# A change to a kernel

A Trainium2 kernel in raw Bass. Each change is traced through the code before it is run; then its result is given, and at the end why.

## The inputs

From the reference program:

~~~python
kernel_name = 'mk_flamingo_gated_d1_seqx_r8_4d8fa7'
~~~

The reference program's inputs, by name, type and shape:

~~~text
x: float32 [16, 256, 128]
ctx_1024: float32 [16, 1601, 128]
mask_BxS2_bf1: bool [16, 1601]
g_xattn: float32 [1]
g_ffn: float32 [1]
L0_xattn_Wq: float32 [128, 1024]
L0_xattn_Wk: float32 [128, 256]
L0_xattn_Wv: float32 [128, 256]
L0_xattn_Wo: float32 [1024, 128]
L0_xattn_rel_pos_bias: float32 [16, 384]
L0_ffn_gate_w: float32 [8, 128]
L0_ffn_w1: float32 [8, 128, 512]
L0_ffn_b1: float32 [8, 512]
L0_ffn_w2: float32 [8, 512, 128]
L0_ffn_b2: float32 [8, 128]
~~~

## The kernel

This version passes the check below. Parts that the changes do not touch are left out, as marked.

~~~python
import concourse.bass as bass
from concourse import mybir
from contextlib import ExitStack
B, M, S2, DM = 16, 256, 1601, 128
H, HKV, D = 16, 4, 64
G = H // HKV
QT = M // 128
KT = (S2 + 127) // 128
KP = KT * 128
UNITS = B * HKV
UC = G * M
MAXREL = 384
NEAR = 5
WIN = (NEAR - 1) * 128 + M
SUM_UNIT = 2.0 ** -6
ERING = 4
NE, HID, TOPC = 8, 512, 2
# ... lines 18 to 23 stand in the diff
PA = G * QT * NCH
PA_STEPS = [2, 2, 2, 2, 3, 3, 3, 3, 1, 3, 3, 3, 2]
assert sum(PA_STEPS) == PA and len(PA_STEPS) == KT
PA_FROM = [sum(PA_STEPS[:t]) for t in range(KT + 1)]
KV_ROUNDS = [(r, min(4, KT - r)) for r in range(0, KT, 4)]
KTR = [(0, 7), (7, KT - 7)]
class Unit:
    def __init__(self, reg, c):
        self.reg, self.c = reg, c
        self.g = c % HKV
    def at(self, d):
        return Unit(self.reg, self.c + d)
    def count(self, k, off=0):
        c = k * self.c + off
        return c if self.reg is None else self.reg * (HKV * k) + c
    def batch(self, k=1, off=0):
        c = k * (self.c // HKV) + off
        return c if self.reg is None else self.reg * k + c
    def is_at_most(self, last):
        return self.reg is not None or self.c <= last
    def is_at_least(self, first):
        return self.reg is not None or self.c >= first
def flamingo_block(nc, x, ctxT, mask, g_x, g_f, wq, wkv, wo2, bias_f, bias_far, gateT, w1, b1T, w2, b2,
                   rope_k, rope_q, ident_in, zero_dram, out):
    F32, F16 = mybir.dt.float32, mybir.dt.float16
    ALU = mybir.AluOpType
    ACT = mybir.ActivationFunctionType
    AX = mybir.AxisListType
    ds = bass.ds
    mb_dram = nc.dram_tensor("mask_bias", [B, KP], F16, kind="Internal").ap()
    ctx = ExitStack()
    with ctx:
# ... lines 56 to 61 left out
        X = sb("X", [128, TT, DM])
        WB = sb("WB", [128, H, WIN])
        K1 = sb("K1", [128, HKV, KP], F16)
        K2 = sb("K2", [128, HKV, KP], F16)
        Q1 = sb("Q1", [128, HKV, UC], F16)
        Q2 = sb("Q2", [128, HKV, UC], F16)
        V = sb("V", [128, HKV, KT, D])
        E = sb("E", [128, ERING, UC])
        esum = sb("esum", [128, 2, UC])
        ctx_sb = sb("ctx_sb", [128, KP])
        kr = sb("kr", [128, KT, D])
# ... lines 73 to 87 left out
        xn = sb("xn", [128, TG, DM])
        xnT = sb("xnT", [128, M])
        ident = sb("ident", [128, 128])
# ... lines 91 to 103 left out
        stats = sb("stats", [128, TT, 6])
        mv = sb("mv", [128, TT, 2])
        std = sb("std", [128, TT])
        rstd = sb("rstd", [128, TT])
        nmr = sb("nmr", [128, TT])
        gx = sb("gx", [128, 2])
        tg_ = sb("tg_", [128, 2])
        gate_sb = sb("gate_sb", [128, NE])
        b1_sb = sb("b1_sb", [128, NE * HC])
        iota_r = sb("iota_r", [128, NE])
        r1 = sb("r1", [128, TT])
        r2 = sb("r2", [128, TT])
        r3 = sb("r3", [128, TT])
        onorm = oraw
        Vf = V[:, :, :, :].rearrange("p g t d -> p (g t d)")
        onerow = Vf[0:1, 0:KP // 2].bitcast(F16)
        bigrow = Vf[0:1, KP // 2:KP // 2 + UC // 2].bitcast(F16)
        mask_u8 = Vf[0:B, 1400:1400 + (S2 + 3) // 4].bitcast(mybir.dt.uint8)[:, 0:S2]
        lg, pr, ga, gb, wsel = (Vf[:, i * TT * NE:(i + 1) * TT * NE].rearrange("p (t e) -> p t e", e=NE)
                                for i in range(5))
        b2_sb = Vf[:, 2048:2048 + NE * DM].rearrange("p (e d) -> p e d", e=NE)
# ... lines 125 to 150 stand in the diff
        block = ctx.enter_context(nc.Block())
        N_CONST = 11
        @block.sync
        def _(sp):
            sp.dma_start(X[:, :, :], x.rearrange("b (q p) d -> p (b q) d", p=128)).then_inc(s["x_in"], 16)
            sp.dma_start(mask_u8[:, :], mask).then_inc(s["x_in"], 16)
            for dst, src in ((ident[:, :], ident_in), (wkv_sb[:, :, :], wkv), (wq_sb[:, :], wq),
# ... lines 158 to 161 left out
                sp.dma_start(dst, src).then_inc(s["const_in"], 16)
            sp.wait_ge(s["init_pool"], 1)
            sp.dma_start(ctx_sb[:, 0:S2], ctxT[0, :, :]).then_inc(s["ctx_in"], 16)
            sp.dma_start(WB[:, :, :], bass.AP(tensor=bias_f.tensor, offset=bias_f.offset,
                                              ap=[[1, 128], [bias_f.shape[1], H], [1, WIN]])).then_inc(s["bias_in"], 16)
            sp.wait_ge(s["init_pool"], 5)
            for g in range(HKV):
                sp.dma_start(K1[D:D + 1, g, :], onerow[:, :]).then_inc(s["rows_in"], 16)
                sp.dma_start(Q1[D + 1:D + 2, g, :], bigrow[:, :]).then_inc(s["rows_in"], 16)
# ... lines 171 to 175 left out
            def max_row(A):
                sp.wait_ge(s["mT_sb"], A.count(1, 1))
                sp.dma_start(Q1[D:D + 1, A.g, :].rearrange("o (a b) -> o a b", b=128), mT[:, :])\
                  .then_inc(s["mrow_in"], 16)
            def unit(u):
                if u.g == 1 and u.is_at_most(UNITS - 4):
                    sp.wait_ge(s["kv_ps"], u.count(4, 4 * 3))
                    sp.dma_start(ctx_sb[:, 0:S2], ctxT[ds(u.batch(1, 1), 1), :, :].rearrange("o d k -> (o d) k"))\
                      .then_inc(s["ctx_in"], 16)
                if u.is_at_most(UNITS - 4):
                    mask_row(u.at(3))
                if u.is_at_most(UNITS - 2):
                    max_row(u.at(1))
            sp.wait_ge(s["mb_up"], 3)
            sp.dma_start(mb_dram, mb16[:, :]).then_inc(s["mb_out"], 16)
            sp.wait_ge(s["mb_out"], 16)
            for P in range(3):
                mask_row(Unit(None, P))
            max_row(Unit(None, 0))
            unit(Unit(None, 0))
# ... lines 196 to 208 stand in the diff
                             X[:, ds(t * TG, TG), :]).then_inc(s["out_done"], 16)
            sp.wait_ge(s["out_done"], 16 * (TT // TG))
        def mask_rope(e, bt):
            m = maskT[:, ds(bt, 1), :].rearrange("p o t -> p (o t)").unsqueeze(2).broadcast_to([128, KT, 2 * D])
            return e.tensor_tensor(rkm[:, :, :, :].rearrange("p t a d -> p t (a d)"),
                                   rk[:, :, :, :].rearrange("p t a d -> p t (a d)"), m, ALU.mult)
        @block.gpsimd
        def _(pool):
            pool.memset(ctx_sb[:, S2:KP], 0.0).then_inc(s["init_pool"], 1)
# ... lines 218 to 221 left out
            def add(u, t):
# ... lines 223 to 232 left out
                else:
                    pool.wait_ge(s["sum_up"], u.count(KT - 1, t - 1))
                    pool.tensor_tensor(acc, acc, E[:, n % ERING, :], ALU.add).then_inc(s["sum_up"], 1)
            def k_low(P, r):
                t0, n = KTR[r]
                pool.wait_ge(s["kh_up"], P.count(2, r + 1))
                pool.tensor_tensor(khl[:, t0:t0 + n, D:2 * D], kr[:, t0:t0 + n, :], khl[:, t0:t0 + n, 0:D],
                                   ALU.subtract).then_inc(s["kl_up"], 1)
            def unit(u):
                for t in range(KT):
                    add(u, t)
                    if t in (7, 9) and u.is_at_most(UNITS - 4):
                        k_low(u.at(3), t // 2 - 3)
                    if t == 0 and u.g == 1 and u.is_at_most(UNITS - 4):
                        pool.wait_ge(s["k_rope"], u.count(16, 48))
                        mask_rope(pool, u.batch(1, 1)).then_inc(s["rkm_up"], 1)
            for P in range(3):
                for r in range(2):
                    k_low(Unit(None, P), r)
            unit(Unit(None, 0))
            with pool.Fori(0, B - 1) as b:
                for i in range(1, HKV + 1):
# ... lines 255 to 260 stand in the diff
            act.activation(std[:, :], std[:, :], ACT.Sqrt).then_inc(s["std_up"], 1)
            act.wait_ge(s["const_in"], 16 * N_CONST)
            act.activation(tg_[:, :], gx[:, :], ACT.Tanh).then_inc(s["tanh_up"], 1)
            act.preload_act_table_set("natural_log_exp_and_others")
            def normalise(bt, n):
                if n is not None:
                    act.wait_ge(s["xt_ps"], n)
                for q in range(QT):
                    last = act.activation(xn[:, q, :], X[:, ds(bt * QT + q, 1), :].rearrange("p o d -> p (o d)"),
                                          ACT.Identity, bias=nmr[:, ds(bt * QT + q, 1)],
                                          scale=rstd[:, ds(bt * QT + q, 1)])
                last.then_inc(s["xn_up"], 1)
            def xt_out(n):
                act.wait_ge(s["xt_ps"], n)
                act.activation(xnT[:, :], mp[:, 0:M], ACT.Copy).then_inc(s["xnT_sb"], 1)
            def kv(P, r):
                t0, n = KV_ROUNDS[r]
                act.wait_ge(s["k_rope"], P.count(16, 4 * r + 3))
                if r == 0 and not P.is_at_least(1):
                    act.wait_ge(s["rows_in"], 16 * 2 * HKV)
# ... lines 281 to 335 left out
            def den(u):
                act.wait_ge(s["den_ps"], u.count(1, 1))
                if u.is_at_least(1):
                    act.wait_ge(s["on_up"], u.count(1))
                act.activation(rden[:, :], mp[:, :], ACT.Ln, scale=SUM_UNIT).then_inc(s["rden_up"], 1)
                act.wait_ge(s["rden_up"], u.count(2, 1))
                act.activation(rden[:, :], rden[:, :], ACT.Exp, scale=-1.0).then_inc(s["rden_up"], 1)
            def unit(u):
                P = u.at(3)
                prep = u.is_at_most(UNITS - 4)
                for t in range(KT):
                    if t == KT - 1:
                        o_out(u)
                    next_x = t == 0 and u.g == 1 and prep
                    if next_x:
                        normalise(u.batch(1, 1), u.batch(1, 1))
                    if t + 1 < KT:
                        exp(u, t + 1)
                    elif u.is_at_most(UNITS - 2):
                        exp(u.at(1), 0)
                    if next_x:
                        xt_out(u.batch(1, 2))
                    if t == 1 and u.is_at_least(1):
                        den(u.at(-1))
# ... lines 360 to 365 stand in the diff
            for P in range(3):
                for r in range(8):
                    prep_round(Unit(None, P), r)
            exp(Unit(None, 0), 0)
            unit(Unit(None, 0))
            with act.Fori(0, B - 1) as b:
                for i in range(1, HKV + 1):
# ... lines 373 to 398 stand in the diff
            pe.wait_ge(s["ident_up"], 1)
            pe.wait_ge(s["init_dve"], 1)
            pe.wait_ge(s["mask_f_up"], 2)
            for t in range(KT):
                last = pe.transpose(mp[:, t * B:(t + 1) * B], mask_f[:, t * 128:(t + 1) * 128], ident[0:B, 0:B])
            last.then_inc(s["mask_ps"], 1)
            pe.wait_ge(s["mask_sb"], 1)
            pe.wait_ge(s["any_up"], 2)
            pe.matmul(mp[:, 0:B], ones[0:B, :], diag16[:, :], start=True, stop=True).then_inc(s["any_ps"], 1)
            pe.wait_ge(s["any_sb"], 1)
            def xt(b_sem):
                pe.wait_ge(s["xn_up"], b_sem)
                for q in range(QT):
                    last = pe.transpose(mp[:, q * 128:(q + 1) * 128], xn[:, q, :], ident[:, :])
                last.then_inc(s["xt_ps"], 1)
            def kv(P, r):
# ... lines 415 to 420 left out
                for j in range(n):
                    last = pe.matmul(mp_kv[:, j, :], ctx_sb[:, (t0 + j) * 128:(t0 + j + 1) * 128],
                                     wkv_sb[:, P.g, :], start=True, stop=True)
                last.then_inc(s["kv_ps"], 1)
            def q_proj(P):
# ... lines 426 to 428 left out
                for q in range(QT):
                    last = pe.matmul(mp[:, q * 256:(q + 1) * 256], xnT[:, q * 128:(q + 1) * 128],
                                     wq_sb[:, P.g * G * D:(P.g + 1) * G * D], start=True, stop=True)
                last.then_inc(s["q_ps"], 1)
            def k_turn(P, r):
# ... lines 434 to 441 left out
                for j in range(n):
                    last = pe.transpose(mp16[:, j * 128:(j + 1) * 128], khl[:, t0 + j, :], ident16[:, :])
                last.then_inc(s["kt_ps"], 1)
            def q_turn(P):
# ... lines 446 to 449 left out
                for j in range(G):
                    for q in range(QT):
                        c = (j * QT + q) * 128
                        last = pe.transpose(mp16[:, c:c + 128], qhl[:, q, j, :], ident16[:, :])
# ... lines 454 to 475 left out
            def scores(u, t, hf):
# ... lines 477 to 485 left out
                last = pe.matmul(stp[n % 2][:, cols], K2[:, u.g, t * 128:(t + 1) * 128], Q2[:, u.g, cols],
# ... lines 487 to 491 left out
            def pv(u, t):
# ... lines 493 to 496 left out
                for hf in range(2):
                    last = pe.matmul(op[hf * 64:hf * 64 + 64, :], V[:, u.g, t, :],
                                     E[:, n % ERING, hf * 512:hf * 512 + 512], start=(t == 0), stop=(t == KT - 1))
                last.then_inc(s["pv_ps"], 1)
            def den(u):
                pe.wait_ge(s["sum_up"], u.count(KT - 1, KT - 1))
                for hf in range(2):
                    last = pe.matmul(mp[hf * 64:hf * 64 + 64, :], ones[:, 0:64],
                                     esum[:, u.g % 2, hf * 512:hf * 512 + 512], start=True, stop=True)
                last.then_inc(s["den_ps"], 1)
            def out_proj(u):
                pe.wait_ge(s["on_up"], u.count(1, 1))
                for q in range(QT):
                    for hh in range(2):
                        last = pe.matmul(mp[:, q * 128:(q + 1) * 128],
                                         onorm[:, hh * 256 + q * 128:hh * 256 + (q + 1) * 128],
                                         wo_sb[:, u.g * 2 + hh, :], start=(hh == 0), stop=(hh == 1))
                last.then_inc(s["wo_ps"], 1)
# ... lines 515 to 523 left out
            def unit(u):
                P, A = u.at(3), u.at(2)
                prep, passa = u.is_at_most(UNITS - 4), u.is_at_most(UNITS - 3)
                for t in range(KT):
# ... lines 528 to 548 left out
                    if t == 2 and u.is_at_most(UNITS - 2):
                        if u.is_at_least(1):
                            pe.wait_ge(s["rden_up"], u.count(2, -1))
# ... lines 552 to 554 left out
                    if t == 3 and u.is_at_least(1):
                        if u.is_at_most(UNITS - 2):
                            pe.wait_ge(s["mT_sb"], u.count(1, 2))
                        else:
                            pe.wait_ge(s["rden_up"], u.count(2, -1))
                        out_proj(u.at(-1))
                    if prep:
                        if t == 4:
                            if u.is_at_least(1):
                                pe.wait_ge(s["y_up"], u.count(1))
                            else:
                                pe.wait_ge(s["mT_sb"], 2)
# ... lines 567 to 572 stand in the diff
                for r in range(8):
                    if P:
                        for i in range(4 * r, 4 * r + 4):
                            chunk(Unit(None, P - 1), i)
                    if r == 0 and P == 1:
                        turned(1)
# ... lines 579 to 584 left out
            scores(Unit(None, 0), 0, 0)
            scores(Unit(None, 0), 0, 1)
            unit(Unit(None, 0))
            with pe.Fori(0, B - 1) as b:
                for i in range(1, HKV + 1):
                    unit(Unit(b, i))
            for i in range(UNITS - 3, UNITS):
# ... lines 592 to 654 stand in the diff
            dve.wait_ge(s["const_in"], 16 * N_CONST)
            dve.tensor_copy(ident16[:, :], ident[:, :]).then_inc(s["ident_up"], 1)
            dve.wait_ge(s["any_up"], 1)
            dve.tensor_scalar(diag16[:, :], ident[0:B, 0:B], any16[:, 0:1], None, ALU.mult).then_inc(s["any_up"], 1)
            dve.wait_ge(s["mb_up"], 2)
            dve.tensor_scalar(mb16[:, 0:S2], mask_t[:, 0:S2], any16[:, 0:1], None, ALU.mult).then_inc(s["mb_up"], 1)
            dve.wait_ge(s["mask_ps"], 1)
            dve.tensor_copy(maskT[:, :, :].rearrange("p b t -> p t b"),
                            mp[:, 0:KT * B].rearrange("p (t b) -> p t b", t=KT)).then_inc(s["mask_sb"], 1)
            dve.wait_ge(s["any_ps"], 1)
            dve.tensor_copy(anyb[:, :], mp[:, 0:B]).then_inc(s["any_sb"], 1)
            dve.wait_ge(s["std_up"], 1)
            dve.reciprocal(rstd[:, :], std[:, :]).then_inc(s["rstd_up"], 1)
            dve.wait_ge(s["rstd_up"], TT + 1)
# ... lines 669 to 751 left out
            def bias(u, t):
# ... lines 753 to 766 left out
            def den(u):
                dve.wait_ge(s["rden_up"], u.count(2, 2))
                dve.wait_ge(s["o_sb"], u.count(1, 1))
                dve.tensor_tensor(onorm[:, :], oraw[:, :], rden[:, :], ALU.mult).then_inc(s["on_up"], 1)
            def residual(u):
                dve.wait_ge(s["wo_ps"], u.count(1, 1))
                if u.is_at_least(1):
                    dve.wait_ge(s["y_up"], u.count(1))
                xs = X[:, ds(u.batch(QT), QT), :].rearrange("p q d -> p (q d)")
                dve.scalar_tensor_tensor(xs, mp[:, 0:M], tg_[:, 0:1], xs, ALU.mult, ALU.add).then_inc(s["y_up"], 1)
            def unit(u):
                P, A = u.at(3), u.at(2)
                prep, passa = u.is_at_most(UNITS - 4), u.is_at_most(UNITS - 3)
                for t in range(KT):
                    first = min(2, PA_STEPS[t])
                    follows = u.is_at_most(UNITS - 2)
                    for i in range(first):
                        if passa:
                            chunk(A, PA_FROM[t] + i)
                        if t == KT - 1 and i == 0 and follows:
                            bias_first(u.at(1), 0)
                    if t + 1 < NEAR:
                        bias(u, t + 1)
                    if t == KT - 1 and follows:
                        bias_first(u.at(1), 1)
                    if t == 0 and u.is_at_least(1) and follows:
                        minus_max(u.at(1))
                    if t == 2 and u.is_at_least(1):
                        den(u.at(-1))
                    if passa:
                        for i in range(PA_FROM[t] + first, PA_FROM[t + 1]):
                            chunk(A, i)
                    if t == 2 and u.is_at_most(UNITS - 2):
                        m_out(u.at(1))
                    if t == 3 and u.is_at_least(1):
                        residual(u.at(-1))
                    if prep:
                        if 4 <= t < 12:
# ... lines 805 to 810 stand in the diff
                dve.tensor_scalar(WB[:, h, :], WB[:, h, :], far[:, h:h + 1], None, ALU.subtract)\
                   .then_inc(s["bias_up"], 1)
            dve.wait_ge(s["bias_up"], H)
            dve.wait_ge(s["any_sb"], 1)
            dve.wait_ge(s["tanh_up"], 1)
            dve.tensor_scalar(tg_[:, 0:1], tg_[:, 0:1], SUM_UNIT, None, ALU.mult).then_inc(s["tanh_up"], 1)
            dve.wait_ge(s["tanh_up"], 2)
            for P in range(3):
# ... lines 819 to 826 left out
                if P == 1:
                    m_out(Unit(None, 0))
            bias_first(Unit(None, 0), 0)
            bias_first(Unit(None, 0), 1)
            unit(Unit(None, 0))
            with dve.Fori(0, B - 1) as b:
                for i in range(1, HKV + 1):
# ... lines 834 to 919 stand in the diff
    def table(pos, scale):
        f = np.repeat(np.outer(pos.astype(np.float32), inv), 2, axis=-1)
        cos, sin = np.cos(f), np.sin(f)
        sin[:, :D // 2] *= -1
        return (np.stack([cos, sin], 1) * np.float32(scale)).astype(np.float32)
    rk = table(np.arange(KP), 1.0).reshape(KT, 128, 2, D).transpose(1, 0, 2, 3)
    rq = table(M - 1 - np.arange(M), D ** -0.5).reshape(QT, 128, 2, D).transpose(1, 0, 2, 3)
    return np.ascontiguousarray(rk), np.ascontiguousarray(rq), np.eye(128, dtype=np.float32)
def kernel(x, ctx_1024, mask_BxS2_bf1, g_xattn, g_ffn, L0_xattn_Wq, L0_xattn_Wk, L0_xattn_Wv, L0_xattn_Wo,
# ... lines 929 to 935 left out
    wk, wv, wo, bias = a(L0_xattn_Wk), a(L0_xattn_Wv), a(L0_xattn_Wo), a(L0_xattn_rel_pos_bias)
# ... lines 937 to 955 left out
~~~

## The check

Each version is built for the chip and then run in the instruction-level simulator with its race detector on. The run must end, and the outputs must be finite and agree with the reference within bounds. A version can fail by a data race, a semaphore race, a deadlock, NaN or inf, wrong values, a read of memory that it has not written, or a refusal by the build. The simulator fills memory that was never written with NaN and refuses most reads of bytes that still belong to an earlier tile.

## Change 1, to the kernel above

~~~diff
--- before.py
+++ after.py
@@ -18,6 +18,9 @@
 HC = HID // 128
 TT = B * QT
 TG = 4
+NG = TT // TG
+GC = TG * 128
+SW = 64.0
 BIG_Q, BIG_K = 32768.0, -30528.0
 CHUNKS = [(0, 320, True), (320, 320, True), (640, 481, False), (1121, 480, False)]
 NCH = len(CHUNKS)
@@ -125,26 +128,35 @@
         mask_f = E[0:B, 0:2, :].rearrange("p a c -> p (a c)")[:, 0:KP]
         mask_t = E[0:B, 2:4, :].rearrange("p a c -> p (a c)")[:, 0:KP]
         WBf = WB[:, :, :].rearrange("p h w -> p (h w)")
-        W1 = WBf[:, 0:NE * HID]
-        W2 = WBf[:, NE * HID:2 * NE * HID]
-        XT2 = WBf[:, 2 * NE * HID:2 * NE * HID + TT * 128]
+        NW = NE * HID
+        W1f = WBf[:, 0:NW]
+        W1h, W1l = (WBf[:, NW:2 * NW].bitcast(F16)[:, i * NW:(i + 1) * NW] for i in range(2))
+        W2f = WBf[:, 2 * NW:3 * NW]
+        W2h, W2l = (WBf[:, 0:NW].bitcast(F16)[:, i * NW:(i + 1) * NW] for i in range(2))
+        XTh = K1[:, :, :].rearrange("p g k -> p (g k)")
+        XTl = K2[:, :, :].rearrange("p g k -> p (g k)")
+        xn2 = (xn[:, :, :], kr[:, 0:2 * TG, :].rearrange("p (j a) d -> p j (a d)", j=TG))
         hid = E[:, :, :].rearrange("p r c -> p (r c)")
+        hid_h = Q1[:, :, :].rearrange("p g c -> p (g c)")
+        hid_l = Q2[:, :, :].rearrange("p g c -> p (g c)")
         oe = esum[:, :, :].rearrange("p a c -> p (a c)")
-        xTs = ctx_sb[:, 0:512]
+        xTf = ctx_sb[:, 0:2 * GC]
         stp = [ps(f"st{i}", UC) for i in range(2)]
         pap = [ps(f"pa{i}", 512) for i in range(2)]
         op = ps("op", 512)
         mp = ps("mp", 512)
         mp16 = mp[:, :].bitcast(F16)
+        xt_bank = (mp, pap[1])
         mp_kv = mp[:, :].rearrange("p (t c) -> p t c", t=4)
-        names = """mb_out const_in x_in ctx_in mrow_in rows_in bias_in ffw_in out_done
+        names = """mb_out const_in x_in ctx_in mrow_in rows_in bias_in w1_in w2_in b2_in out_done
             init_pool init_dve ident_up mask_f_up mask_ps mask_sb any_up any_ps any_sb mb_up bias_up
             var_up std_up rstd_up tanh_up rkm_up xn_up xt_ps xnT_sb kv_ps v_sb k_rope kh_up kl_up
             kt_ps k2_sb k1_sb q_ps q_rope qh_up ql_up qt_ps q2_sb q1_sb
             pa_ps pa_seen pa_max pm_red m16_up mt_ps mT_sb st_ps st_half bias_done e_up pv_ps sum_up o_sb den_ps
             rden_up on_up wo_ps y_up
-            f_stats f_std f_rstd f_xn f_xt_ps f_xT_act f_xT_dve f_lg_ps f_lg f_sub f_exp f_gate
-            f_h_ps f_gelu f_o_ps f_ob f_y""".split()
+            ln_stats ln_mv ln_var ln_log ln_rstd w1_hi w1_lo w2_hi w2_lo
+            f_xn f_xt_ps f_xhi f_xf f_xlo f_lg_ps f_lg f_max f_sub f_exp f_iota f_gate
+            f_h_ps f_gelu f_hi f_lo_pool f_lo_dve f_o_ps f_ob f_y""".split()
         s = {n: sem(n) for n in names}
         mbrow_in = [sem(f"mbrow_in{g}") for g in range(HKV)]
         zrow_in = [sem(f"zrow_in{g}") for g in range(HKV)]
@@ -196,13 +208,15 @@
             with sp.Fori(0, B - 1) as b:
                 for i in range(1, HKV + 1):
                     unit(Unit(b, i))
-            for i in range(UNITS - 3, UNITS):
-                unit(Unit(None, i))
+            unit(Unit(None, UNITS - 3))
+            unit(Unit(None, UNITS - 2))
+            sp.wait_ge(s["pa_max"], PA * UNITS)
+            sp.wait_ge(s["bias_done"], (NEAR + 1) * (UNITS - 2))
+            sp.dma_start(W1f.rearrange("p (e h) -> p e h", e=NE), w1.rearrange("e d h -> d e h")).then_inc(s["w1_in"], 16)
             sp.wait_ge(s["bias_done"], (NEAR + 1) * UNITS)
+            sp.dma_start(W2f, w2).then_inc(s["w2_in"], 16)
             sp.wait_ge(s["pv_ps"], KT * UNITS)
-            sp.dma_start(b2_sb[:, :, :], b2.partition_broadcast(128)).then_inc(s["ffw_in"], 16)
-            sp.dma_start(W1.rearrange("p (e h) -> p e h", e=NE), w1.rearrange("e d h -> d e h")).then_inc(s["ffw_in"], 16)
-            sp.dma_start(W2, w2).then_inc(s["ffw_in"], 16)
+            sp.dma_start(b2_sb[:, :, :], b2.partition_broadcast(128)).then_inc(s["b2_in"], 16)
             with sp.Fori(0, TT // TG) as t:
                 sp.wait_ge(s["f_y"], t * (NE * TG) + NE * TG)
                 sp.dma_start(out[ds(t * (TG // QT), TG // QT), :, :].rearrange("b (q p) d -> p (b q) d", p=128),
@@ -255,6 +269,16 @@
                     unit(Unit(b, i))
             for i in range(UNITS - 3, UNITS):
                 unit(Unit(None, i))
+            pool.nop().then_inc(s["f_lo_pool"], 2 * (HC - 1))
+            with pool.Fori(0, NG) as t:
+                for e in range(NE):
+                    for c in range(HC - 1):
+                        if c == 0:
+                            pool.wait_ge(s["f_o_ps"], t * NE + e + 1)
+                        pool.wait_ge(s["f_hi"], t * (NE * HC) + (e + 2) * HC + c + 1)
+                        h = slice(((e % 2) * HC + c) * GC, ((e % 2) * HC + c + 1) * GC)
+                        pool.tensor_tensor(hid_l[:, h], hid[:, h], hid_h[:, h], ALU.subtract)\
+                            .then_inc(s["f_lo_pool"], 1)
         @block.scalar
         def _(act):
             act.wait_ge(s["var_up"], 1)
@@ -360,6 +384,33 @@
                     if prep:
                         if 4 <= t < 12:
                             prep_round(P, t - 4)
+                    if u.reg is None and u.c == UNITS - 2 and t == 9:
+                        rstd_of(0, TT - QT, 1)
+                    if u.reg is None and u.c == UNITS - 1 and 5 <= t < 5 + NG - 1:
+                        tokens_out(t - 5)
+                    if u.reg is None and u.c == UNITS - 1 and 9 <= t:
+                        w2_high(t - 9)
+            def rstd_of(a, b, n):
+                act.wait_ge(s["ln_var"], n)
+                act.activation(std[:, a:b], std[:, a:b], ACT.Ln).then_inc(s["ln_log"], 1)
+                act.wait_ge(s["ln_log"], n)
+                act.activation(rstd[:, a:b], std[:, a:b], ACT.Exp, scale=-0.5).then_inc(s["ln_rstd"], 1)
+            def tokens_out(k):
+                act.wait_ge(s["f_xt_ps"], k + 1)
+                act.activation(XTh[:, k * GC:(k + 1) * GC], xt_bank[k % 2][:, :], ACT.Copy).then_inc(s["f_xhi"], 1)
+                if k >= 2:
+                    act.wait_ge(s["f_lg_ps"], k - 1)
+                act.activation(xTf[:, (k % 2) * GC:(k % 2 + 1) * GC], xt_bank[k % 2][:, :], ACT.Copy)\
+                   .then_inc(s["f_xf"], 1)
+            def gate_exp(a, b, n):
+                act.wait_ge(s["f_sub"], n)
+                act.activation(pr[:, a:b, :], lg[:, a:b, :], ACT.Exp).then_inc(s["f_exp"], 1)
+            def w2_high(q):
+                if q == 0:
+                    act.wait_ge(s["w1_lo"], NE // 2)
+                    act.wait_ge(s["w2_in"], 16)
+                c = slice(q * 2 * HID, (q + 1) * 2 * HID)
+                act.activation(W2h[:, c], W2f[:, c], ACT.Copy, scale=SW).then_inc(s["w2_hi"], 1)
             act.wait_ge(s["rstd_up"], TT + 2)
             normalise(0, None)
             xt_out(1)
@@ -373,26 +424,23 @@
                     unit(Unit(b, i))
             for i in range(UNITS - 3, UNITS):
                 unit(Unit(None, i))
+            act.nop().then_inc(s["f_gelu"], HC)
             den(Unit(None, UNITS - 1))
-            act.wait_ge(s["f_stats"], 2 * TT + 1)
-            act.activation(std[:, :], std[:, :], ACT.Sqrt).then_inc(s["f_std"], 1)
-            act.nop().then_inc(s["f_xT_act"], 1)
-            with act.Fori(0, TT // TG) as t:
-                act.wait_ge(s["f_xt_ps"], t + 2)
-                act.activation(xTs, stp[0][:, 0:512], ACT.Copy).then_inc(s["f_xT_act"], 1)
-            act.wait_ge(s["f_sub"], 2)
-            act.activation(pr[:, :, :], lg[:, :, :], ACT.Exp).then_inc(s["f_exp"], 1)
-            act.nop().then_inc(s["f_gelu"], HC)
-            with act.Fori(0, TT // TG) as t:
+            gate_exp(0, TT - TG, 1)
+            rstd_of(TT - QT, TT, 2)
+            tokens_out(NG - 1)
+            gate_exp(TT - TG, TT, 2)
+            with act.Fori(0, NG) as t:
                 for e in range(NE):
+                    act.wait_ge(s["f_hi"], t * (NE * HC) + (e + 1) * HC)
+                    act.wait_ge(s["f_lo_pool"], t * (NE * (HC - 1)) + (e + 1) * (HC - 1))
+                    act.wait_ge(s["f_lo_dve"], t * NE + e + 1)
                     for c in range(HC):
                         k = e * HC + c
                         act.wait_ge(s["f_h_ps"], t * (NE * HC) + k + 1)
-                        if c == 0:
-                            act.wait_ge(s["f_o_ps"], t * NE + e + 1)
-                        act.activation(hid[:, ((e % 2) * HC + c) * 512:((e % 2) * HC + c + 1) * 512],
-                                       stp[k // 2 % 2][:, 512 * (k % 2):512 * (k % 2) + 512], ACT.Gelu,
-                                       bias=b1_sb[:, k:k + 1]).then_inc(s["f_gelu"], 1)
+                        act.activation(hid[:, ((e % 2) * HC + c) * GC:((e % 2) * HC + c + 1) * GC],
+                                       stp[k // 2 % 2][:, GC * (k % 2):GC * (k % 2) + GC], ACT.Gelu,
+                                       bias=b1_sb[:, k:k + 1], scale=1.0 / SW).then_inc(s["f_gelu"], 1)
         @block.tensor
         def _(pe):
             pe.wait_ge(s["const_in"], 16 * N_CONST)
@@ -567,6 +615,24 @@
                         if 4 <= t < 12:
                             prep_round(P, t - 4)
                     pv(u, t)
+                    if u.reg is None and u.c == UNITS - 1:
+                        if 5 <= t < 5 + NG - 1:
+                            tokens_turn(t - 5)
+                        if 6 <= t < 6 + NG - 1:
+                            gate_logits(t - 6)
+            def tokens_turn(k):
+                pe.wait_ge(s["f_xn"], k + 1)
+                if k >= 2:
+                    pe.wait_ge(s["f_xlo"], k - 1)
+                for j in range(TG):
+                    last = pe.transpose(xt_bank[k % 2][:, j * 128:(j + 1) * 128], xn2[k % 2][:, j, :], ident[:, :])
+                last.then_inc(s["f_xt_ps"], 1)
+            def gate_logits(k):
+                pe.wait_ge(s["f_xf"], k + 1)
+                for j in range(TG):
+                    a, c = (k % 2) * GC + j * 128, (k * TG + j) * NE
+                    last = pe.matmul(pap[0][:, c:c + NE], xTf[:, a:a + 128], gate_sb[:, :], start=True, stop=True)
+                last.then_inc(s["f_lg_ps"], 1)
             xt(1)
             pe.wait_ge(s["xnT_sb"], 1)
             for P in range(3):
@@ -592,63 +658,70 @@
                 unit(Unit(None, i))
             last_u = Unit(None, UNITS - 1)
             pe.wait_ge(s["y_up"], UNITS - 1)
+            pe.wait_ge(s["f_xlo"], NG - 1)
             den(last_u)
-            pe.wait_ge(s["rden_up"], 2 * UNITS - 1)
-            out_proj(last_u)
-            pe.nop().then_inc(s["f_xt_ps"], 1)
-            with pe.Fori(0, TT // TG) as t:
-                pe.wait_ge(s["f_xn"], t + 1)
-                pe.wait_ge(s["f_xT_dve"], t + 1)
-                pe.wait_ge(s["f_xT_act"], t + 1)
-                for j in range(TG):
-                    last = pe.transpose(stp[0][:, j * 128:(j + 1) * 128], xn[:, j, :], ident[:, :])
-                last.then_inc(s["f_xt_ps"], 1)
-                pe.wait_ge(s["f_xT_act"], t + 2)
-                pe.wait_ge(s["f_lg"], t + 1)
-                for j in range(TG):
-                    last = pe.matmul(mp[:, j * NE:(j + 1) * NE], xTs[:, j * 128:(j + 1) * 128], gate_sb[:, :],
-                                     start=True, stop=True)
-                last.then_inc(s["f_lg_ps"], 1)
-            pe.wait_ge(s["ffw_in"], 48)
-            pe.wait_ge(s["f_xT_dve"], TT // TG + 1)
             def up(t, e):
+                xc = ds(t * GC, GC)
                 for c in range(HC):
                     k = e * HC + c
+                    wc = slice(k * 128, (k + 1) * 128)
                     pe.wait_ge(s["f_gelu"], t * (NE * HC) + k + 1)
-                    pe.matmul(stp[k // 2 % 2][:, 512 * (k % 2):512 * (k % 2) + 512], W1[:, k * 128:(k + 1) * 128],
-                              XT2[:, ds(t * 512, 512)], start=True, stop=True).then_inc(s["f_h_ps"], 1)
+                    bank = stp[k // 2 % 2][:, GC * (k % 2):GC * (k % 2) + GC]
+                    pe.matmul(bank, W1h[:, wc], XTh[:, xc], start=True, stop=False)
+                    pe.matmul(bank, W1h[:, wc], XTl[:, xc], start=False, stop=False)
+                    pe.matmul(bank, W1l[:, wc], XTh[:, xc], start=False, stop=True).then_inc(s["f_h_ps"], 1)
             def down(t, e):
-                pe.wait_ge(s["f_gelu"], t * (NE * HC) + (e + 2) * HC)
+                pe.wait_ge(s["f_hi"], t * (NE * HC) + (e + 3) * HC)
+                pe.wait_ge(s["f_lo_pool"], t * (NE * (HC - 1)) + (e + 3) * (HC - 1))
+                pe.wait_ge(s["f_lo_dve"], t * NE + e + 3)
                 pe.wait_ge(s["f_ob"], t * NE + e + 1)
                 for j in range(TG):
                     for c in range(HC):
-                        a = ((e % 2) * HC + c) * 512 + j * 128
-                        last = pe.matmul(pap[e % 2][:, j * 128:(j + 1) * 128], hid[:, a:a + 128],
-                                         W2[:, (e * HC + c) * 128:(e * HC + c + 1) * 128],
-                                         start=(c == 0), stop=(c == HC - 1))
+                        a = ((e % 2) * HC + c) * GC + j * 128
+                        wc = slice((e * HC + c) * 128, (e * HC + c + 1) * 128)
+                        o = pap[e % 2][:, j * 128:(j + 1) * 128]
+                        pe.matmul(o, hid_h[:, a:a + 128], W2h[:, wc], start=(c == 0), stop=False)
+                        pe.matmul(o, hid_h[:, a:a + 128], W2l[:, wc], start=False, stop=False)
+                        last = pe.matmul(o, hid_l[:, a:a + 128], W2h[:, wc], start=False, stop=(c == HC - 1))
                 last.then_inc(s["f_o_ps"], 1)
-            pe.nop().then_inc(s["f_o_ps"], 2)
-            with pe.Fori(0, TT // TG) as t:
-                up(t, 0)
+            def group(t, last):
                 for e in range(NE):
                     if e + 1 < NE:
                         up(t, e + 1)
+                    elif not last:
+                        up(t + 1, 0)
                     down(t, e)
+            pe.nop().then_inc(s["f_o_ps"], 2)
+            pe.wait_ge(s["w1_hi"], 1)
+            pe.wait_ge(s["w1_lo"], NE // 2)
+            up(0, 0)
+            pe.wait_ge(s["rden_up"], 2 * UNITS - 1)
+            out_proj(last_u)
+            tokens_turn(NG - 1)
+            gate_logits(NG - 1)
+            pe.wait_ge(s["f_lg"], 2)
+            pe.wait_ge(s["w2_hi"], NE // 2)
+            pe.wait_ge(s["w2_lo"], NE // 2)
+            with pe.Fori(0, NG - 1) as t:
+                group(t, False)
+            group(NG - 1, True)
         @block.vector
         def _(dve):
             dve.memset(ones[:, :], 1.0).then_inc(s["init_dve"], 1)
             dve.memset(mask_f, 0.0).then_inc(s["mask_f_up"], 1)
+            for e in range(NE):
+                dve.memset(iota_r[:, e:e + 1], float(NE - e)).then_inc(s["f_iota"], 1)
             dve.memset(mb16[:, S2:KP], BIG_K).then_inc(s["mb_up"], 1)
             dve.wait_ge(s["x_in"], 32)
             dve.wait_ge(s["mask_f_up"], 1)
             dve.tensor_copy(mask_f[:, 0:S2], mask_u8[:, :]).then_inc(s["mask_f_up"], 1)
             for j in range(TT):
-                dve.bn_stats(stats[:, j, :], X[:, j, :]).then_inc(s["f_stats"], 1)
+                dve.bn_stats(stats[:, j, :], X[:, j, :]).then_inc(s["ln_stats"], 1)
             dve.wait_ge(s["mask_f_up"], 2)
             dve.tensor_reduce(any16[:, :], mask_f, AX.X, ALU.max).then_inc(s["any_up"], 1)
             dve.tensor_scalar(mask_t, mask_f, -1.0, -BIG_K, ALU.add, ALU.mult).then_inc(s["mb_up"], 1)
             for j in range(TT):
-                dve.wait_ge(s["f_stats"], j + 1)
+                dve.wait_ge(s["ln_stats"], j + 1)
                 dve.bn_aggr(mv[:, j, :], stats[:, j, :]).then_inc(s["rstd_up"], 1)
             dve.wait_ge(s["rstd_up"], TT)
             dve.tensor_scalar(std[:, :], mv[:, :, 1], 1e-5, None, ALU.add).then_inc(s["var_up"], 1)
@@ -805,6 +878,60 @@
                             prep_round(P, t - 4)
                     if t == 12 and passa:
                         maxima(A)
+                    if u.reg is None and u.c == UNITS - 2:
+                        if t == 5:
+                            token_stats(0, TT - QT)
+                        if t == 8:
+                            token_var(0, TT - QT)
+                    if u.reg is None and u.c == UNITS - 1:
+                        if t == 0:
+                            w1_high()
+                        if t in (1, 4):
+                            w1_low(t // 2)
+                            w1_low(t // 2 + 1)
+                        if 4 <= t < 4 + NG - 1:
+                            token_norm(t - 4)
+                        if 5 <= t < 5 + NG - 1:
+                            token_low(t - 5)
+                        if t >= 10:
+                            w2_low(t - 10)
+            def token_stats(a, b):
+                for j in range(a, b):
+                    dve.bn_stats(stats[:, j, :], X[:, j, :]).then_inc(s["ln_stats"], 1)
+            def token_var(a, b):
+                for j in range(a, b):
+                    dve.wait_ge(s["ln_stats"], TT + j + 1)
+                    dve.bn_aggr(mv[:, j, :], stats[:, j, :]).then_inc(s["ln_mv"], 1)
+                dve.wait_ge(s["ln_mv"], b)
+                dve.tensor_scalar(std[:, a:b], mv[:, a:b, 1], 1e-5, None, ALU.add).then_inc(s["ln_var"], 1)
+            def w1_high():
+                dve.wait_ge(s["w1_in"], 16)
+                dve.wait_ge(s["bias_done"], (NEAR + 1) * (UNITS - 1))
+                dve.tensor_scalar(W1h, W1f, SW, None, ALU.mult).then_inc(s["w1_hi"], 1)
+            def w1_low(q):
+                c = slice(q * 2 * HID, (q + 1) * 2 * HID)
+                dve.wait_ge(s["w1_hi"], 1)
+                dve.scalar_tensor_tensor(W1l[:, c], W1f[:, c], SW, W1h[:, c], ALU.mult, ALU.subtract)\
+                   .then_inc(s["w1_lo"], 1)
+            def w2_low(q):
+                c = slice(q * 2 * HID, (q + 1) * 2 * HID)
+                dve.wait_ge(s["w2_hi"], q + 1)
+                dve.scalar_tensor_tensor(W2l[:, c], W2f[:, c], SW, W2h[:, c], ALU.mult, ALU.subtract)\
+                   .then_inc(s["w2_lo"], 1)
+            def token_norm(k):
+                dve.wait_ge(s["ln_rstd"], 1 if k < NG - 1 else 2)
+                if k >= 2:
+                    dve.wait_ge(s["f_xt_ps"], k - 1)
+                for j in range(TG):
+                    i = k * TG + j
+                    last = dve.tensor_scalar(xn2[k % 2][:, j, :], X[:, i, :], mv[:, i, 0:1], rstd[:, i:i + 1],
+                                             ALU.subtract, ALU.mult)
+                last.then_inc(s["f_xn"], 1)
+            def token_low(k):
+                dve.wait_ge(s["f_xhi"], k + 1)
+                dve.wait_ge(s["f_xf"], k + 1)
+                c = slice(k * GC, (k + 1) * GC)
+                dve.tensor_tensor(XTl[:, c], xt_bank[k % 2][:, :], XTh[:, c], ALU.subtract).then_inc(s["f_xlo"], 1)
             mask_rope(nc.vector, 0).then_inc(s["rkm_up"], 1)
             dve.wait_ge(s["bias_in"], 16)
             for h in range(H):
@@ -834,86 +961,98 @@
                     unit(Unit(b, i))
             for i in range(UNITS - 3, UNITS):
                 unit(Unit(None, i))
-            last_u = Unit(None, UNITS - 1)
-            den(last_u)
-            residual(last_u)
-            dve.wait_ge(s["y_up"], UNITS)
-            for j in range(TT):
-                dve.bn_stats(stats[:, j, :], X[:, j, :]).then_inc(s["f_stats"], 1)
-            for j in range(TT):
-                dve.wait_ge(s["f_stats"], TT + j + 1)
-                dve.bn_aggr(mv[:, j, :], stats[:, j, :]).then_inc(s["f_rstd"], 1)
-            dve.wait_ge(s["f_rstd"], TT)
-            dve.tensor_scalar(std[:, :], mv[:, :, 1], 1e-5, None, ALU.add).then_inc(s["f_stats"], 1)
-            dve.wait_ge(s["f_std"], 1)
-            dve.reciprocal(rstd[:, :], std[:, :]).then_inc(s["f_rstd"], 1)
-            dve.memset(iota_r[:, :], 0.0).then_inc(s["f_rstd"], 1)
-            dve.wait_ge(s["f_rstd"], TT + 2)
-            for e in range(NE):
-                dve.memset(iota_r[:, e:e + 1], float(NE - e)).then_inc(s["f_rstd"], 1)
-            dve.nop().then_inc(s["f_xT_dve"], 1)
-            dve.nop().then_inc(s["f_lg"], 1)
-            with dve.Fori(0, TT // TG) as t:
-                dve.wait_ge(s["f_xt_ps"], t + 1)
-                for j in range(TG):
-                    last = dve.tensor_scalar(xn[:, j, :], X[:, ds(t * TG + j, 1), :].rearrange("p o d -> p (o d)"),
-                                             mv[:, ds(t * TG + j, 1), 0:1].rearrange("p o d -> p (o d)"),
-                                             rstd[:, ds(t * TG + j, 1)], ALU.subtract, ALU.mult)
-                last.then_inc(s["f_xn"], 1)
-                dve.wait_ge(s["f_xt_ps"], t + 2)
-                dve.wait_ge(s["f_xT_act"], t + 2)
-                dve.tensor_copy(XT2[:, ds(t * 512, 512)], stp[0][:, 0:512]).then_inc(s["f_xT_dve"], 1)
-                dve.wait_ge(s["f_lg_ps"], t + 1)
-                dve.tensor_copy(lg[:, ds(t * TG, TG), :], mp[:, 0:TG * NE].rearrange("p (j e) -> p j e", e=NE))\
-                   .then_inc(s["f_lg"], 1)
-            def wide(v):
-                return v[:, :].unsqueeze(2).broadcast_to([128, TT, NE])
             g_count = [0]
             def gate(ins):
                 g_count[0] += 1
                 ins.then_inc(s["f_gate"], 1)
                 dve.wait_ge(s["f_gate"], g_count[0])
-            dve.wait_ge(s["f_lg"], TT // TG + 1)
-            dve.tensor_reduce(r1[:, :], lg[:, :, :], AX.X, ALU.max).then_inc(s["f_sub"], 1)
-            dve.wait_ge(s["f_sub"], 1)
-            dve.tensor_tensor(lg[:, :, :], lg[:, :, :], wide(r1), ALU.subtract).then_inc(s["f_sub"], 1)
-            dve.wait_ge(s["f_exp"], 1)
-            gate(dve.tensor_reduce(r1[:, :], pr[:, :, :], AX.X, ALU.add))
-            gate(dve.reciprocal(r2[:, :], r1[:, :]))
-            gate(dve.tensor_tensor(pr[:, :, :], pr[:, :, :], wide(r2), ALU.mult))
-            order = iota_r[:, :].unsqueeze(1).broadcast_to([128, TT, NE])
-            def first_max(src, sel, best):
-                gate(dve.tensor_reduce(best[:, :], src, AX.X, ALU.max))
-                gate(dve.tensor_tensor(sel, src, wide(best), ALU.is_equal))
-                gate(dve.tensor_tensor(sel, sel, order, ALU.mult))
-                gate(dve.tensor_reduce(r3[:, :], sel, AX.X, ALU.max))
-                gate(dve.tensor_tensor(sel, order, wide(r3), ALU.is_equal))
-            first_max(pr[:, :, :], wsel[:, :, :], r1)
-            gate(dve.tensor_scalar(ga[:, :, :], wsel[:, :, :], -2.0, None, ALU.mult))
-            gate(dve.tensor_tensor(ga[:, :, :], ga[:, :, :], pr[:, :, :], ALU.add))
-            first_max(ga[:, :, :], gb[:, :, :], r2)
-            gate(dve.tensor_tensor(wsel[:, :, :], wsel[:, :, :], gb[:, :, :], ALU.add))
-            gate(dve.tensor_tensor(wsel[:, :, :], wsel[:, :, :], pr[:, :, :], ALU.mult))
-            gate(dve.scalar_tensor_tensor(r3[:, :], r1[:, :], 1e-9, r2[:, :], ALU.add, ALU.add))
-            gate(dve.reciprocal(r1[:, :], r3[:, :]))
-            gate(dve.tensor_tensor(wsel[:, :, :], wsel[:, :, :], wide(r1), ALU.mult))
-            gate(dve.tensor_scalar(wsel[:, :, :], wsel[:, :, :], tg_[:, 1:2], None, ALU.mult))
-            dve.nop().then_inc(s["f_ob"], 1)
-            dve.wait_ge(s["ffw_in"], 48)
-            with dve.Fori(0, TT // TG) as t:
+            def gate_start(a, b, n):
+                def wide(v):
+                    return v[:, a:b].unsqueeze(2).broadcast_to([128, b - a, NE])
+                dve.wait_ge(s["f_lg_ps"], b // TG)
+                dve.tensor_copy(lg[:, a:b, :], pap[0][:, a * NE:b * NE].rearrange("p (t e) -> p t e", e=NE))\
+                   .then_inc(s["f_lg"], 1)
+                dve.wait_ge(s["f_lg"], n)
+                dve.tensor_reduce(r1[:, a:b], lg[:, a:b, :], AX.X, ALU.max).then_inc(s["f_max"], 1)
+                dve.wait_ge(s["f_max"], n)
+                dve.tensor_tensor(lg[:, a:b, :], lg[:, a:b, :], wide(r1), ALU.subtract).then_inc(s["f_sub"], 1)
+            def gate_weights(a, b, n):
+                def wide(v):
+                    return v[:, a:b].unsqueeze(2).broadcast_to([128, b - a, NE])
+                order = iota_r[:, :].unsqueeze(1).broadcast_to([128, b - a, NE])
+                p_, w_, a_, b_ = (v[:, a:b, :] for v in (pr, wsel, ga, gb))
+                q1, q2, q3 = (v[:, a:b] for v in (r1, r2, r3))
+                def first_max(src, sel, best, best_wide):
+                    gate(dve.tensor_reduce(best, src, AX.X, ALU.max))
+                    gate(dve.tensor_tensor(sel, src, best_wide, ALU.is_equal))
+                    gate(dve.tensor_tensor(sel, sel, order, ALU.mult))
+                    gate(dve.tensor_reduce(q3, sel, AX.X, ALU.max))
+                    gate(dve.tensor_tensor(sel, order, wide(r3), ALU.is_equal))
+                dve.wait_ge(s["f_exp"], n)
+                gate(dve.tensor_reduce(q1, p_, AX.X, ALU.add))
+                gate(dve.reciprocal(q2, q1))
+                gate(dve.tensor_tensor(p_, p_, wide(r2), ALU.mult))
+                first_max(p_, w_, q1, wide(r1))
+                gate(dve.tensor_scalar(a_, w_, -2.0, None, ALU.mult))
+                gate(dve.tensor_tensor(a_, a_, p_, ALU.add))
+                first_max(a_, b_, q2, wide(r2))
+                gate(dve.tensor_tensor(w_, w_, b_, ALU.add))
+                gate(dve.tensor_tensor(w_, w_, p_, ALU.mult))
+                gate(dve.scalar_tensor_tensor(q3, q1, 1e-9, q2, ALU.add, ALU.add))
+                gate(dve.reciprocal(q1, q3))
+                gate(dve.tensor_tensor(w_, w_, wide(r1), ALU.mult))
+                gate(dve.tensor_scalar(w_, w_, tg_[:, 1:2], None, ALU.mult))
+            def hidden_parts(t, e):
+                for c in range(HC):
+                    h = slice(((e % 2) * HC + c) * GC, ((e % 2) * HC + c + 1) * GC)
+                    if c == 0:
+                        dve.wait_ge(s["f_o_ps"], t * NE + e + 1)
+                    dve.wait_ge(s["f_gelu"], t * (NE * HC) + (e + 1) * HC + c + 1)
+                    dve.tensor_copy(hid_h[:, h], hid[:, h]).then_inc(s["f_hi"], 1)
+                dve.wait_ge(s["f_hi"], t * (NE * HC) + (e + 3) * HC)
+                dve.tensor_tensor(hid_l[:, h], hid[:, h], hid_h[:, h], ALU.subtract).then_inc(s["f_lo_dve"], 1)
+            def expert_out(t, e):
+                dve.wait_ge(s["f_o_ps"], t * NE + e + 3)
+                o = oe[:, (e % 2) * GC:(e % 2 + 1) * GC].rearrange("p (j d) -> p j d", j=TG)
+                b2e = b2_sb[:, e:e + 1, :].broadcast_to([128, TG, DM])
+                dve.scalar_tensor_tensor(o, pap[e % 2][:, :].rearrange("p (j d) -> p j d", j=TG), 1.0 / SW, b2e,
+                                         ALU.mult, ALU.add).then_inc(s["f_ob"], 1)
+                dve.wait_ge(s["f_ob"], t * NE + e + 3)
+                for j in range(TG):
+                    xs = X[:, ds(t * TG + j, 1), :].rearrange("p o d -> p (o d)")
+                    w = wsel[:, ds(t * TG + j, 1), e:e + 1].rearrange("p o d -> p (o d)")
+                    if e:
+                        dve.wait_ge(s["f_y"], t * (NE * TG) + (e - 1) * TG + j + 1)
+                    dve.scalar_tensor_tensor(xs, o[:, j, :], w, xs, ALU.mult, ALU.add).then_inc(s["f_y"], 1)
+            def group(t, last):
                 for e in range(NE):
-                    dve.wait_ge(s["f_o_ps"], t * NE + e + 3)
-                    o = oe[:, (e % 2) * 512:(e % 2) * 512 + 512].rearrange("p (j d) -> p j d", j=TG)
-                    b2e = b2_sb[:, e:e + 1, :].broadcast_to([128, TG, DM])
-                    dve.tensor_tensor(o, pap[e % 2][:, :].rearrange("p (j d) -> p j d", j=TG), b2e, ALU.add)\
-                       .then_inc(s["f_ob"], 1)
-                    dve.wait_ge(s["f_ob"], t * NE + e + 2)
-                    for j in range(TG):
-                        xs = X[:, ds(t * TG + j, 1), :].rearrange("p o d -> p (o d)")
-                        w = wsel[:, ds(t * TG + j, 1), e:e + 1].rearrange("p o d -> p (o d)")
-                        if e:
-                            dve.wait_ge(s["f_y"], t * (NE * TG) + (e - 1) * TG + j + 1)
-                        dve.scalar_tensor_tensor(xs, o[:, j, :], w, xs, ALU.mult, ALU.add).then_inc(s["f_y"], 1)
+                    if e + 1 < NE:
+                        hidden_parts(t, e + 1)
+                    elif not last:
+                        hidden_parts(t + 1, 0)
+                    expert_out(t, e)
+            dve.wait_ge(s["pv_ps"], KT * (UNITS - 2))
+            gate_start(0, TT - TG, 1)
+            w2_low(NE // 2 - 1)
+            last_u = Unit(None, UNITS - 1)
+            den(last_u)
+            gate_weights(0, TT - TG, 1)
+            residual(last_u)
+            dve.wait_ge(s["y_up"], UNITS)
+            token_stats(TT - QT, TT)
+            token_var(TT - QT, TT)
+            token_norm(NG - 1)
+            token_low(NG - 1)
+            gate_start(TT - TG, TT, 2)
+            dve.nop().then_inc(s["f_hi"], 2 * HC)
+            dve.nop().then_inc(s["f_lo_dve"], 2)
+            dve.nop().then_inc(s["f_ob"], 2)
+            dve.wait_ge(s["b2_in"], 16)
+            hidden_parts(0, 0)
+            with dve.Fori(0, NG - 1) as t:
+                group(t, False)
+            gate_weights(TT - TG, TT, 2)
+            group(NG - 1, True)
 def _constants():
     import numpy as np
     inv = np.float32(1) / (np.float64(10000.0) ** (np.arange(0, D, 2, dtype=np.float32) / np.float32(D)).astype(np.float64)).astype(np.float32)
~~~

### Trace

1. The diff in order.
- Constants: NG = 8, GC = 512, SW = 64.
- Aliases: WB is cut into W1f, W1h/W1l, W2f and W2h/W2l. XTh is K1, XTl is K2, hid_h is Q1, hid_l is Q2, xTf is ctx_sb[:, 0:1024], xn2 is xn and kr. The transpose banks are mp and pap[1].
- Semaphores: ffw_in is split in three, and many f_, ln_ and w names are new.
- sync: earlier weight loads, and the call of unit 63 removed.
- gpsimd: a tail loop for hid_l.
- scalar: rstd_of, tokens_out, gate_exp, w2_high, a new tail.
- tensor: tokens_turn, gate_logits, three-matmul up/down.
- vector: early iota, statistics, splits, norms, gating in two parts.

2. Aliases of WB. WB has 16*768 = 12288 fp32 columns and NW = 4096, so 3*NW fills it exactly. If unit group g uses heads 4g..4g+3, the groups lie at 0..3072, 3072..6144, 6144..9216 and 9216..12288. W1f covers 0..4096 (g0, g1), W1h 4096..6144, W1l 6144..8192 (g2), W2f 8192..12288 (g2, g3). W2h and W2l overwrite W1f.

3. Does a load hit bias data still in use? The W1f load waits `(NEAR + 1) * (UNITS - 2)` = 372, so units 0..61 (61 is g1) are done, and pa_max 2048 covers pass A. w1_high waits 378, so unit 62 (g2) is done. W2f waits 384, all units. The body of chunk is left out; PA = 32 per unit matches one pa_max per chunk. Each region is free when it is written.

4. W2h over W1f: w2_high waits `w1_lo` at NE // 2 = 4. The lows run at t = 1 (q 0, 1) and t = 4 (q 2, 3). w2_high runs q 0..3 at t = 9..12; w2_low runs q 0..2 at t = 10..12, with q 3 after the units. Each waits w2_hi q+1, hence after the last W1f read.

5. Removed SP call of unit 63: its g is 3, and both tests `UNITS - 4` and `UNITS - 2` fail for c = 63, so it issued nothing. Nothing is lost.

6. Statistics. ln_stats starts with 32 increments, reaches 62 after rows 0..29 and 64 at the end; token_var waits TT+j+1, which is 62 for j = 29 and 64 for j = 31. Could X rows 28 and 29 still change at unit 62, t = 5? They belong to batch 14, whose last residual is unit 59; residual(61) at t = 3 waits y_up 61. The sums are current. Rows 30 and 31 wait `y_up` 64. ln_mv waits 30 and 32, ln_var and ln_log 1 and 2.

7. K1 and K2 reused while unit 63 runs: KP = 1664, and g3 starts at column 4992. tokens_out k = 0..6 writes up to 3584, k = 7 up to 4096, within g0..g2. tokens_out waits f_xt_ps, set by a PE transpose issued after the scores of unit 62; the Trainium skill's TensorE page says matmuls complete in program order. XTl waits f_xhi and f_xf after that.

8. Transpose banks. k = 0 writes mp at t = 5, waiting f_xn 1 from token_norm(0) at DVE t = 4, behind residual(62) at t = 3, which read mp. k = 1 writes pap[1] after pass A has ended. For k >= 2, `f_xlo, k - 1` means token_low(k-2) finished, and it had waited f_xhi and f_xf, so both ACT reads ended before the DVE read. The PSUM page warns that even two reads of one bank collide; these are serial. Last mp use, k = 6: PE waits f_xlo 7 before den.

9. Possible cycle in unit 63, middle trip t = 7. PE: tokens_turn(2) needs f_xn 3 (DVE t = 6) and f_xlo 1 (DVE t = 5); gate_logits(1) needs f_xf 2 (ACT t = 6). ACT: tokens_out(2) needs f_xt_ps 3 and f_lg_ps 1 (PE t = 6). DVE: token_norm(3) needs f_xt_ps 2. All look backward. The left-out scores waits cannot be seen in full, but exp(u, t+1) precedes tokens_out as printed.

10. xTf: the last ctx load is issued at unit 57, and the K/V work for unit 63 ends in unit 60, so the buffer is free. Halves alternate, guarded by f_lg_ps. kr and xn have no later preparation either.

11. Gate. lg, pr, ga, gb, wsel end at 1280, inside V groups 0 and 1 (0..1664); pv_ps 13*62 closes that. b2_sb at 2048..3072 is loaded after pv_ps 13*64. gate_start waits f_lg_ps 7, then 8. Does gate_logits(7) write pap[0] under the first gate_start read? It needs f_xf 8, hence f_xn 8, which DVE issues after that read. No overlap.

12. iota_r is written at the top and f_iota has no wait. DVE later waits mask_f_up 2, set by a copy behind those memsets on the strict FIFO, so the values have landed long before `order` is read.

13. The tail handover: PE den, then up(0, 0), which needs f_gelu 1..4 from the ACT nop placed before den, and XTh/XTl group 0, ready by f_xlo 7. stp is free: pv of t = 12 waited for the exponentials. DVE den, gate_weights (f_exp 1 from ACT after den) and residual follow; out_proj waits rden_up 127 and on_up 64. Then tokens_turn(7), tokens_out(7), token_low(7), gate_logits(7), f_lg 2. No wait points forward.

14. Expert counts. f_hi starts at 8, f_lo_pool 6, f_lo_dve 2, f_ob 2, f_o_ps 2, f_gelu 4.
- e = 0, t = 0: pool waits f_hi 9 for c = 0, which is 8 + 1; down waits 12, 9, 3 and f_ob 1.
- e = 2: gelu waits f_hi 12, f_lo_pool 9, f_lo_dve 3, that is expert 0 split; hid_h writes wait f_o_ps 3, that is down(0).
- t = 6, e = 7: up(7, 0) and hidden_parts(7, 0) use t+1, with 32, 24 and 8 per group; pool runs all eight groups.
The slot reuses agree.

15. pap reuse by down(0): PE waits f_lg 2, behind the DVE copy of pap[0] and token_low(7) on pap[1]. Weights for rows 28..31 are computed before group 7 reads them; f_exp 2 is waited. SP's output waits f_y 32 per group.

16. Cycle in group: down(e) needs parts(e), issued by DVE before expert_out(e-1); parts(e+1) needs up(e+1), issued before down(e), and down(e-1). The order descends, no loop.

17. Operands: Pool touches only SBUF; PE pairs are fp16 with fp16 or fp32 with fp32; each up output is 512 fp32, one bank. In down, the start of column block j clears the bits of finished blocks only.

18. Values: W1 and W2 are scaled by 64, undone by `scale=1.0 / SW` before the bias and by 1/64 before b2. The hi/lo split drops the lo*lo product. exp(-0.5 ln v) gives rstd; its error scales all logits of a token alike.

19. Forecast: no fault was found. The riskiest new access is W2h and W2l over W1f, closed by `act.wait_ge(s["w1_lo"], NE // 2)`; the next is the reuse of mp and pap[1], closed by f_xlo. The residual doubt is the hidden body of chunk and its pa_max count.

Verdict before the run: it passes the check (chance of passing: 85 in 100).

### Result

The version passed the check.

## Why change 1 passed

A near version failed with a data race:

~~~text
PsumBankConflict: PSUM bank conflict (core 0): PE WRITE(mp) and the earlier DVE READ(mp) both use PSUM bank 7, partitions 0-31, and nothing orders them: the earlier instruction is DVE instruction #5324 and engine PE is only synchronized with DVE instructions through #5321.
Prior Instruction I-8229 : DVE TensorTensor wait:S[f_xf]>=7 out=[dt.float16@K2_set+3072:[[6656, 128], [1, 512]]] in=[dt.float32@mp_set:[[512, 128], [1, 512]], dt.float16@K1_set+3072:[[6656, 128], [1, 512]]] op=AluOpType.subtract  update:S[f_xlo]++1
[cut]
~~~

From that version to this one:

~~~diff
--- before.py
+++ after.py
@@ -425,4 +425,5 @@
             for i in range(UNITS - 3, UNITS):
                 unit(Unit(None, i))
+            act.nop().then_inc(s["f_gelu"], HC)
             den(Unit(None, UNITS - 1))
             gate_exp(0, TT - TG, 1)
@@ -430,5 +431,4 @@
             tokens_out(NG - 1)
             gate_exp(TT - TG, TT, 2)
-            act.nop().then_inc(s["f_gelu"], HC)
             with act.Fori(0, NG) as t:
                 for e in range(NE):
@@ -659,4 +659,5 @@
             last_u = Unit(None, UNITS - 1)
             pe.wait_ge(s["y_up"], UNITS - 1)
+            pe.wait_ge(s["f_xlo"], NG - 1)
             den(last_u)
             def up(t, e):
@@ -694,5 +695,4 @@
             pe.wait_ge(s["w1_hi"], 1)
             pe.wait_ge(s["w1_lo"], NE // 2)
-            pe.wait_ge(s["f_xlo"], 1)
             up(0, 0)
             pe.wait_ge(s["rden_up"], 2 * UNITS - 1)
~~~

The riskiest place is the reuse of PSUM bank `mp` where unit 63 ends. `tokens_turn(6)` puts its transposes in `mp`. ACT reads them, then DVE's `token_low(6)` reads them, then PE's `den(last_u)` writes `mp` again. PE's `pe.wait_ge(s["f_xlo"], NG - 1)` waits for 7, which `token_low(0)` to `token_low(6)` post, so that last read is over before `den` writes.

The near version lacked this line before `den` and had only `pe.wait_ge(s["f_xlo"], 1)` before `up(0, 0)`. The diff also moves ACT's `f_gelu` nop ahead of `den`. By the printed lines the near version would have stuck there too: `up(0, 0)` waited for a nop behind `tokens_out(NG - 1)`, which needs `tokens_turn(NG - 1)`, issued after `up(0, 0)`. That is a second fault, which the message does not report. The message names the reader of the race: output `K2_set+3072` is 6*512, and the wait is `f_xf` at 7, hence `token_low(6)`. The PE writer is cut from the message; `den` is likely, as the first PE write of `mp` after `tokens_turn(6)`.

PE was synchronized through DVE #5321, likely the last `token_norm(6)` instruction, known through `f_xn` 7. After it come `token_low(5)`, `w2_low(0)` and `token_low(6)`, three more, which gives #5324. The old `y_up` wait at 63 reaches only `residual(62)`, at trip 3.

The rule is in the PSUM skill page: two engines may not use one bank and quadrant at once. The message applies it to partitions 0-31.

On a chip. No chip run of this version is shown, and a pass in the simulator leaves that open.

The trace in hindsight. The forecast was right. Step 8 decided it: "PE waits f_xlo 7 before den" is the line whose absence failed the near version.

Step 9 is false in "All look backward": `tokens_out(2)` in trip 7 needs `f_xt_ps` 3, which `tokens_turn(2)` posts in the same trip 7. No cycle follows from the printed lines, since that turn needs only `f_xn` 3 and `f_xlo` 1, both from trip 6 or earlier.

Steps 3, 9 and 13 lean on left-out lines: the body of `chunk`, the waits of `scores`, and the waits of `pv`. The pass settles the doubt about the `pa_max` count for the simulator: 32 per unit gives 2048, and the `w1` load was neither blocked nor reported.

To carry over. When a PSUM bank gains a second reader on another engine, check that the next matmul into that bank is ordered behind the last reader's final read, for instance by a wait for its count or for a later one of that engine, including at the hand-over from loop to tail.
